# A change to a kernel

A Trainium2 kernel in raw Bass. Each change is traced through the code before it is run; then its result is given, and at the end why.

## The inputs

From the reference program:

~~~python
kernel_name = 'mk_pixart_seq_d1_seqx_r2_222b25'
~~~

The reference program's inputs, by name, type and shape:

~~~text
x: float32 [16, 256, 512]
cond_1024: float32 [16, 512]
ctx_1024: float32 [16, 256, 512]
L0_xcond_ln1_w: float32 [1024, 512]
L0_xcond_ln1_b: float32 [1024]
L0_xcond_ln2_w: float32 [1024, 512]
L0_xcond_ln2_b: float32 [1024]
L0_xcond_ln3_w: float32 [1024, 512]
L0_xcond_ln3_b: float32 [1024]
L0_xcond_qkv_w: float32 [1536, 512]
L0_xcond_sa_out_w: float32 [512, 512]
L0_xcond_q_w: float32 [512, 512]
L0_xcond_k_w: float32 [512, 512]
L0_xcond_v_w: float32 [512, 512]
L0_xcond_ca_out_w: float32 [512, 512]
L0_xcond_ffn_w1: float32 [2048, 512]
L0_xcond_ffn_b1: float32 [2048]
L0_xcond_ffn_w2: float32 [512, 2048]
L0_xcond_ffn_b2: float32 [512]
~~~

## The kernel

This version passes the check below. Parts that the changes do not touch are left out, as marked.

~~~python
from contextlib import ExitStack
import concourse.bass as bass
import numpy as np
from concourse import mybir
F32 = mybir.dt.float32
F32R = mybir.dt.float32r
ACT = mybir.ActivationFunctionType
ALU = mybir.AluOpType
AX = mybir.AxisListType
P = 128
EPS = 1e-5
ROPE_BASE = 10000.0
MATS = "qkvo"
KC = 4
T = 2
LAG = 8
def stage_order(B):
    N = 2 * B
    places = {}
    def put(place, *step):
        places.setdefault(place, []).append(step)
    def weight_rows(place, rows, gap):
        for n, row in enumerate(rows):
            if n < 4:
                put(place, "w_load", *row)
        for n, row in enumerate(rows):
            put(place + gap * (n + 1), "w_split", *row)
            if n + 4 < len(rows):
                put(place + gap * (n + 1), "w_load", *rows[n + 4])
    def layer_rows(layer, m):
        return [(layer, m, c) for c in range(KC)]
    def spread(first, count, units):
        last = {}
        for n, unit in enumerate(units):
            place = first + n * count // len(units)
            put(place, *unit)
            last[unit[:4]] = place
        return last
    def project(m, i, t):
        return [("project", m, i, t, c) for c in range(KC)]
    def turns(last):
        for step, place in last.items():
            put(place + 5, "rope_high", *step[1:])
            put(place + 7, "rope_low", *step[1:])
            put(place + 7, "spill", *step[1:])
    def shares(*stretches):
        last = {}
        for first, count, units in stretches:
            last.update(spread(first, count, units))
        return last
    for i in range(-1, N):
        p, ahead = 48 * i, i + 2
        if 0 <= i < 4:
            n, h = 1 + i // 2, i % 2
            for c in range(KC):
                put(p + 20 if i == 0 else p - 14, "mod_load", n, h, c)
            for k, kind in enumerate(("mod", "mod_copy", "mod_turn", "mod_add")):
                put(p + 30 + k, kind, n, h)
        if ahead < N + 2:
            put(p - 13, "stats", ahead, 0)
            put(p - 5, "stats", ahead, 1)
            put(p - 4, "norm", ahead)
            put(p + 1, "scale", ahead, 0)
            put(p + 5, "scale", ahead, 1)
            x_place = p + (31 if ahead == B else 16)
            for half in range(2):
                put(x_place + 3 * half, "turn_x", ahead, half)
                put(x_place + 2 + 3 * half, "x_high", ahead, half)
                put(x_place + 4 + 3 * half, "x_low", ahead, half)
        if ahead < N:
            if ahead >= B:
                put(p - 10, "ctx_load", ahead)
                put(p + 6, "ctx_split", ahead)
            k, q, v = (project(m, ahead, 0) + project(m, ahead, 1) for m in "kqv")
            if ahead < B:
                turns(shares((p + 29, 6, k[:4]), (p + 45, 7, k[4:])))
                spread(p + 66, 11, v)
            else:
                turns(spread(p + 18, 11, k))
                if ahead == B:
                    spread(p + 45, 7, v)
                else:
                    shares((p + 29, 6, v[:4]), (p + 45, 7, v[4:]))
            turns(spread(p + 52, 14, q))
        if i >= 1:
            put(p + 20, "res_load", i - 1)
            spread(p + 36, 9, [("project", "o", i - 1, t, c) for cs in (range(KC - 1), (KC - 1,)) for t in range(T) for c in cs])
            put(p + 47, "store", i - 1)
        if i == B - 2:
            weight_rows(p + 6, layer_rows(1, "k"), 2)
            weight_rows(p + 30, layer_rows(1, "v"), 2)
            weight_rows(p + 38, layer_rows(1, "q"), 2)
        if i == B:
            weight_rows(p + 45, layer_rows(1, "o"), 2)
        if i == N - 2:
            weight_rows(p - 14, [("ffn", k % (3 * KC), 0) for k in range(KC, 4 * KC)], 4)
    for G in range(2 * N):
        for half in range(2):
            put(24 * G + 12 * half + 10, "max_split", G, half)
            put(24 * G + 12 * half + 19, "max_turn", G, half)
            put(24 * G + 12 * half + 20, "max_copy", G, half)
        if G:
            put(24 * G - 20, "stack", "k", G)
            put(24 * G - 17, "stack", "q", G)
    for quad in range(4 * N):
        place = 3 * (4 * quad + LAG + 5) + 2
        for n, kind in enumerate(("mix", "invert", "divide", "o_split", "o_low")):
            put(place + 2 * n, kind, quad)
    rows = {m: layer_rows(0, m) for m in MATS}
    for c, row in enumerate(rows["o"]):
        put(4 * c + 4, "w_split", *row)
    yield ("pick",)
    for h in range(2):
        yield ("mod_load", 0, h, None)
    for row in rows["k"]:
        yield ("w_load", *row)
    for t in range(T):
        yield ("stats", 0, t)
    yield ("norm", 0)
    for t in range(T):
        yield ("scale", 0, t)
    for h in range(2):
        for kind in ("mod", "mod_copy", "mod_turn", "mod_add"):
            yield (kind, 0, h)
    for half in range(2):
        yield ("turn_x", 0, half)
    def split(m, cs, after=None):
        for c in cs:
            yield ("w_split", *rows[m][c])
            if after:
                yield ("w_load", *rows[after][c])
    def rotated(m, t):
        for kind in ("rope_high", "rope_low", "spill"):
            yield (kind, m, 0, t)
        if t == 0:
            yield ("stack", m, 0)
    yield ("x_high", 0, 0)
    yield ("x_low", 0, 0)
    yield from split("k", (0, 1), "q")
    yield ("x_high", 0, 1)
    yield ("x_low", 0, 1)
    yield from split("k", (2, 3), "q")
    early = [step for place in sorted(places) if place < -24 for step in places.pop(place)]
    turns_of_x = ("turn_x", "x_high", "x_low")
    yield from (step for step in early if step[0] not in turns_of_x)
    yield from project("k", 0, 0)
    yield from split("q", (0, 1), "v")
    yield from rotated("k", 0)
    yield from (step for step in early if step[0] in turns_of_x)
    yield from project("k", 0, 1)
    yield from split("q", (2, 3), "v")
    yield from rotated("k", 1)
    for t in range(T):
        yield from project("q", 0, t)
        yield from split("v", (2 * t, 2 * t + 1), "o")
        yield from rotated("q", t)
    yield ("b1_load",)
    for place in sorted(place for place in places if place < 0):
        yield from places.pop(place)
    for t in range(T):
        yield from project("v", 0, t)
    HEADS = 16 * N
    for n in range(HEADS + LAG + 6):
        for part in range(3):
            if part == 0 and n < HEADS:
                yield ("scores", n)
            if part == 1 and n >= LAG and n - LAG < HEADS:
                yield ("weigh", n - LAG)
            for step in places.pop(3 * n + part, ()):
                yield step
    assert not places, places
    yield ("res_load", N - 1)
    for t in range(T):
        yield from project("o", N - 1, t)
    yield ("store", N - 1)
def block_kernel(nc, x, condT, ctxT, lnT, lnb, attnT, w1T, b1, w2T, b2, cos, sin, pick, ident_in, x1, x2, out):
    B, L, D = x.shape
    H = 2 * pick.shape[1]
    HD = D // H
    HALF = HD // 2
    F = b1.shape[1] * P
    HG = H // 2
    FC = F // P
    ROWS = 3 * HD
    OH = 4
    MROWS = ROWS + 2 * OH
    N_ITEMS = 2 * B
    EARLY = 3 * KC
    order = list(stage_order(B))
    kinds = {}
    nth = {}
    for step in order:
        kinds[step[0]] = kinds.get(step[0], 0) + 1
        nth[step] = kinds[step[0]]
    products, raw_turn = {}, {}
    for step in order:
        if step[0] == "project" and step[4] == KC - 1:
            products[step[1:4]] = len(products) + 1
    ropes = {}
    for m, i, t in products:
        if m in "qk":
            ropes[m, i, t] = len(ropes) + 1
    values, sums = {}, {}
    for m, i, t in products:
        if m == "v":
            values[i, t] = len(values) + 1
        if m == "o":
            sums[i, t] = len(sums) + 1
    NW = 4
    slot_loads, turn = [0] * NW, 0
    for step in order:
        if step[0] == "w_load":
            slot = turn % NW
            turn += 1
        elif step[0] == "mod_load" and step[1]:
            slot = step[3]
        else:
            continue
        slot_loads[slot] += 1
        raw_turn[step] = (slot, slot_loads[slot])
    raw_before, held = {}, {}
    for step in order:
        if step in raw_turn:
            slot = raw_turn[step][0]
            raw_before[step] = held.get(slot)
            held[slot] = step
    bank_users = []
    for step in order:
        if step[0] == "turn_x":
            bank_users.append(step)
        elif (step[0] == "project" and step[4] == 0) or step[0] in ("mod", "mod_turn"):
            bank_users.append(step)
    bank_turn = {step: n for n, step in enumerate(bank_users)}
    NB = 3
    score_users = [step for step in order if step[0] in ("scores", "weigh", "max_turn")]
    score_turn = {step: n for n, step in enumerate(score_users)}
    NS = 4
    with ExitStack() as whole:
        turned = {m: nc.dram_tensor(f"{m}_turned", (2, D, 2, L), F32, kind="Internal").ap() for m in "qk"}
        def sem(name):
            return whole.enter_context(nc.semaphore(name))
        def keep(name, shape, dt=F32):
            return whole.enter_context(nc.sbuf_tensor(name, shape, dt))
        ident = keep("ident", [P, P])
        gb = keep("gb", [P, 3, 2 * KC, B])
        neg_half = keep("neg_half", [P, 4])
        w_hi, w_lo = (keep(f"w_{part}", [P, 4 * KC, D], F32R) for part in ("hi", "lo"))
        xx_hi, xx_lo = (keep(f"xx_{part}", [P, 2, KC, L], F32R) for part in ("hi", "lo"))
        res = keep("res", [P, T, D])
        b1_sb = keep("b1_sb", [P, F // P])
        x_out, b1_in = sem("x_out"), sem("b1_in")
        def hidden_row(k):
            c = k // 2
            if k % 2 == 0:
                return w1T[:, c * P:(c + 1) * P].rearrange("(k p) f -> p k f", p=P)
            return w2T[c * P:(c + 1) * P, :]
        def hidden_view(k, raw):
            return raw.rearrange("p (k f) -> p k f", k=KC) if k % 2 == 0 else raw
        w_split = sem("w_split")
        with ExitStack() as stage:
            def sb(name, shape, dt=F32):
                return stage.enter_context(nc.sbuf_tensor(name, shape, dt))
            w_raw = sb("w_raw", [P, NW, D])
            ln_b = sb("ln_b", [P, 3, 2 * KC])
            cond_sb = sb("cond_sb", [P, (KC + 1) * B])
            cos_sb = sb("cos_sb", [P, L])
            pick_sb = sb("pick_sb", [P, OH])
            sin_sb = sb("sin_sb", [P, 2, L])
            xn = sb("xn", [P, T, D])
            stats = sb("stats", [P, T, 6])
            mv = sb("mv", [P, T, 2])
            rstd_in = sb("rstd_in", [P, T])
            rstd = sb("rstd", [P, T])
            xT = sb("xT", [P, KC, L])
            (x_hi, ctx_hi), (x_lo, ctx_lo) = ([both[:, n, :, :] for n in range(2)] for both in (xx_hi, xx_lo))
            rope_c = [sb(f"rope_c{n}", [P, 2, L]) for n in range(2)]
            rope_s = sb("rope_s", [P, 2, L])
            NT = 2
            rot_hi, rot_lo = (sb(f"rot_{part}", [P, NT, 2, L], F32R) for part in ("hi", "lo"))
            NG = 3
            qT = sb("qT", [MROWS, NG, HG, L], F32R)
            kT = sb("kT", [MROWS, NG, HG, L], F32R)
            NV = 3
            v_sb = [sb(f"v_sb{n}", [P, T, D]) for n in range(NV)]
            neg_max = [sb(f"neg_max{n}", [P, T, HG]) for n in range(2)]
            max_parts = sb("max_parts", [P, T, MROWS])
            NP = 6
            prob = sb("prob", [P, NP, T, L])
            sums_sb = sb("sums_sb", [P, NP, L])
            ones = sb("ones", [P, HD])
            o_sb = sb("o_sb", [P, L])
            o_hi = sb("o_hi", [P, KC, L], F32R)
            o_lo = sb("o_lo", [P, KC, L], F32R)
            def psum(name, n):
                return stage.enter_context(nc.psum_tensor(name, [P, n, 512], F32))
            ps_s = psum("ps_s", NS)
# ... lines 297 to 308 left out
            STACKS = {"q": 2, "k": 3}
# ... lines 310 to 325 left out
            def by_halves(w, row, m):
                if m not in ("q", "k"):
                    return w[:, row, :]
                return w[:, row, :].rearrange("p (s h d) -> p h s d", s=2, d=HALF)
            def bank(step):
                return bank_turn[step] % NB
# ... lines 332 to 348 left out
            def score_bank(step):
                return score_turn[step] % NS
            def scores_left(step):
                n = score_turn[step] - NS
                if n < 0:
                    return None
                old = score_users[n]
                return {"scores": max_done, "weigh": exp_done, "max_turn": maxes_copied}[old[0]], nth[old]
            def sides(m, i):
                if m == "o":
                    return o_hi, o_lo
                if i < B and i % 2 == 0 or B <= i < N_ITEMS and m in "kv" or i == N_ITEMS + 1:
                    return ctx_hi, ctx_lo
                return x_hi, x_lo
            def x_users(i):
                before = i - 2 if i < B or i > N_ITEMS else i - 1
                readers = "qkv" if before < B else "q" if i <= N_ITEMS else "kv"
                return max(products[m, before, t] for m in readers for t in range(T))
            def raw_left(step):
                old = raw_before[step]
                if old is None:
                    return None
                if old[0] == "w_load":
                    return w_split, nth["w_split", *old[1:]]
                return mod_turned, nth["mod_turn", *old[1:3]]
            def x_ready(m, i, c):
                if m == "o":
                    return o_lo_done, KC * i + c + 1
                half = c // 2
                if m in "kv" and i >= B:
                    return ctx_low_done, 2 * (i - B) + half + 1
                return x_low_done, nth["x_low", i, half]
            def last_use(m, layer, c):
                return nth["project", m, layer * B + B - 1, 1, c]
            def rot_free(n):
                m, i, t = list(ropes)[n - 1 - NT]
                return spilled[m][t], 32 * (i + 1)
            def attention_tensor(eng):
                for step in order:
# ... lines 388 to 394 left out
                    if kind == "mod":
# ... lines 396 to 399 left out
                        for c in range(KC):
                            if n:
                                slot, loads = raw_turn["mod_load", n, h, c]
                                eng.wait_ge(raw_in[slot], 16 * loads)
                                row = w_raw[:, slot, :]
                            else:
                                eng.wait_ge(first_in[h][c // 2], 16)
                                row = first_mods[h][c]
# ... lines 408 to 427 left out
                    elif kind == "project":
# ... lines 429 to 435 left out
                        for j, (a, w) in enumerate(((hi, w_hi), (hi, w_lo), (lo, w_hi))):
# ... lines 437 to 440 left out
                            for s in range(2):
                                ins = eng.matmul(ps_g[:, b, s * L:(s + 1) * L], w[:, row, (T * s + t) * P:(T * s + t + 1) * P], a[:, c, :],
                                                 start=c == 0 and j == 0 and s == 0, stop=c == KC - 1 and j == 2, skip_group_check=True)
                        ins.then_inc(product_done if c == KC - 1 else rows_used, 1)
                    elif kind == "scores":
                        n = step[1]
# ... lines 447 to 494 left out
            def attention_scalar(eng):
# ... lines 496 to 502 left out
                for step in order:
                    kind = step[0]
                    if kind == "w_split":
                        layer, m, c = step[1:]
                        slot, loads = raw_turn["w_load", layer, m, c]
                        row = m if layer == "ffn" else MATS.index(m) * KC + c
                        eng.wait_ge(raw_in[slot], 16 * loads)
                        if layer == 1:
                            used = nth["project", m, B - 1, 1, c] - products[m, B - 1, 1]
                            if c == KC - 1:
                                eng.wait_ge(product_done, products[m, B - 1, 1])
                            else:
                                eng.wait_ge(rows_used, used + 1)
                        if layer == "ffn":
                            eng.wait_ge(product_done, products[MATS[m // KC], 2 * B - 1, 1])
                        eng.activation(by_halves(w_hi, row, m), w_raw[:, slot, :], ACT.Copy).then_inc(w_hi_done, 1)
# ... lines 519 to 524 left out
                    elif kind == "turn_x":
# ... lines 526 to 530 left out
                        if i and half == 0:
                            if i < B or i >= N_ITEMS:
                                eng.wait_ge(x_low_done, nth["x_low", i - 1, 1])
                            else:
                                eng.wait_ge(ctx_low_done, 2 * (i - B + 1))
                        eng.wait_ge(x_turned, nth[step])
                        for c in range(2):
                            k = 2 * half + c
                            ins = eng.activation(xT[:, k, :], ps_g[:, bank(step), c * L:(c + 1) * L], ACT.Identity,
                                                 bias=gb[:, layer, KC + k, b:b + 1], scale=gb[:, layer, k, b:b + 1])
                        ins.then_inc(x_full, 1)
                    elif kind == "x_high":
# ... lines 543 to 548 left out
                    elif kind == "ctx_split":
                        i = step[1]
                        eng.wait_ge(ctx_in, 16 * (i - B + 1))
                        before, readers = (i - 1, "kv") if i > B else (i - 2, "qkv")
                        eng.wait_ge(product_done, max(products[m, before, t] for m in readers for t in range(T)))
                        for half in range(2):
# ... lines 555 to 578 left out
                    elif kind == "weigh":
# ... lines 580 to 583 left out
                        eng.activation(prob[:, n % NP, :, :].rearrange("p t l -> p (t l)"), ps_s[:, score_bank(step), :], ACT.Exp,
                                       scale=HD ** -0.5).then_inc(exp_done, 1)
                    elif kind == "invert":
                        quad = step[1]
# ... lines 588 to 591 left out
                        eng.wait_ge(log_done, quad + 1)
                        eng.activation(o_sb[:, :], o_sb[:, :], ACT.Exp, scale=-1.0).then_inc(den_inverted, 1)
                    elif kind == "o_split":
                        quad = step[1]
# ... lines 596 to 600 left out
            def attention_vector(eng):
# ... lines 602 to 604 left out
                for step in order:
                    kind = step[0]
                    if kind == "stats":
                        i, t = step[1:]
                        eng.wait_ge(x_in, 16 * (i + 1))
                        if i:
                            eng.wait_ge(norm_means, T * i)
                        eng.bn_stats(stats[:, t, :], xn[:, t, :]).then_inc(norm_stats, 1)
                    elif kind == "norm":
                        i = step[1]
                        eng.wait_ge(norm_stats, T * (i + 1))
                        if i:
                            eng.wait_ge(x_normed, T * i)
                        for t in range(T):
                            eng.bn_aggr(mv[:, t, :], stats[:, t, :]).then_inc(norm_means, 1)
                        eng.wait_ge(norm_means, T * (i + 1))
                        if i:
                            eng.wait_ge(rstd_done, i)
                        eng.tensor_scalar(rstd_in[:, :], mv[:, :, 1], EPS, None, ALU.add).then_inc(norm_var, 1)
                    elif kind == "scale":
                        i, t = step[1:]
                        eng.wait_ge(rstd_done, i + 1)
                        eng.tensor_scalar(xn[:, t, :], xn[:, t, :], mv[:, t, 0:1], rstd[:, t:t + 1],
                                          ALU.subtract, ALU.mult).then_inc(x_normed, 1)
                    elif kind == "mod_add":
# ... lines 630 to 636 left out
                        for c in range(KC):
                            if c:
                                eng.wait_ge(mod_added, KC * (nth[step] - 1) + c)
                            ins = eng.tensor_tensor(mine, of_chunk[:, c, :, 0:B], mine if c else before, ALU.add)
                            ins.then_inc(mod_added, 1)
                        if h == 0:
                            eng.wait_ge(mod_added, KC * nth[step])
                            eng.tensor_scalar(mine, mine, 1.0, None, ALU.add).then_inc(gb_ready, 1)
                    elif kind == "w_split":
                        layer, m, c = step[1:]
                        slot = raw_turn["w_load", layer, m, c][0]
                        row = m if layer == "ffn" else MATS.index(m) * KC + c
                        eng.wait_ge(w_hi_done, nth[step])
                        eng.tensor_tensor(by_halves(w_lo, row, m), w_raw[:, slot, :], by_halves(w_hi, row, m).bitcast(F32),
# ... lines 651 to 710 left out
            def attention_gpsimd(eng):
                eng.memset(ones[:, :], 1.0).then_inc(ones_set, 1)
                eng.wait_ge(constants_set, 1)
                for step in order:
                    kind = step[0]
                    if kind == "norm":
                        i = step[1]
                        eng.wait_ge(norm_var, i + 1)
# ... lines 719 to 751 left out
            def attention_sync(eng):
                def load_x(i):
                    layer, b = divmod(i, B)
                    if i:
                        eng.wait_ge(x_turned, nth["turn_x", i - 1, 1])
                    if layer:
                        eng.wait_ge(x_out, 16 * (i - B + 1))
                    eng.dma_start(xn[:, :, :], (x, x1, x2)[layer][b].rearrange("(t p) d -> p t d", p=P)).then_inc(x_in, 16)
                load_x(0)
                eng.dma_start(cond_sb[:, 0:KC * B].rearrange("p (c b) -> p c b", b=B), condT.rearrange("(c p) b -> p c b", p=P)).then_inc(small_in["cond"], 16)
                for step in order:
# ... lines 763 to 765 left out
                    elif kind == "mod_load":
                        n, h, c = step[1:]
                        source = lnT[n, :, h * D:(h + 1) * D].rearrange("(c p) d -> p c d", p=P)
                        if n == 0:
                            for part in range(2):
                                row = prob_row[:, 2 * (2 * h + part) * D:2 * (2 * h + part + 1) * D] if 2 * h + part < 3 else sums_row[:, 0:2 * D]
                                eng.dma_start(row.rearrange("p (c d) -> p c d", d=D), source[:, 2 * part:2 * part + 2, :]).then_inc(first_in[h][part], 16)
                            continue
# ... lines 774 to 777 left out
                    elif kind == "w_load":
                        layer, m, c = step[1:]
                        slot = raw_turn[step][0]
                        if left := raw_left(step):
                            eng.wait_ge(*left)
                        if layer == "ffn":
                            eng.dma_start(hidden_view(m, w_raw[:, slot, :]), hidden_row(m)).then_inc(raw_in[slot], 16)
                        else:
                            eng.dma_start(w_raw[:, slot, :],
                                          attnT[layer, MATS.index(m), c * P:(c + 1) * P, :]).then_inc(raw_in[slot], 16)
# ... lines 788 to 803 left out
                    elif kind == "stack":
# ... lines 805 to 810 left out
                        if m == "q":
                            eng.dma_start(qT[0:2 * HD, G % NG, :, :].bitcast(F32),
                                          heads.rearrange("(h d) s l -> (d s) h l", d=HD)).then_inc(stack_in[m][g], 16)
                            eng.dma_start(qT[2 * HD:ROWS, G % NG, :, :].bitcast(F32),
                                          heads[:, 0].rearrange("(h d) l -> d h l", d=HD)).then_inc(stack_in[m][g], 16)
                        else:
                            for s in range(2):
                                eng.dma_start(kT[s:2 * HD:2, G % NG, :, :].bitcast(F32),
# ... lines 819 to 821 left out
                    elif kind == "res_load":
                        i = step[1]
                        layer, b = divmod(i, B)
                        if i:
                            eng.wait_ge(x_out, 16 * i)
                        eng.dma_start(res[:, :, :], (x1 if layer else x)[b].rearrange("(t p) d -> p t d", p=P)).then_inc(res_in, 16)
                    elif kind == "store":
                        i = step[1]
                        layer, b = divmod(i, B)
                        eng.wait_ge(res_added, sums[i, 1])
                        eng.dma_start((x2 if layer else x1)[b].rearrange("(t p) d -> p t d", p=P), res[:, :, :]).then_inc(x_out, 16)
            with nc.Block() as block:
                block.tensor(attention_tensor)
# ... lines 835 to 838 left out
        with ExitStack() as stage:
            def sb(name, shape, dt=F32):
                return stage.enter_context(nc.sbuf_tensor(name, shape, dt))
            U = 4 * P
            UT = U // P
            NU = B * L // U
            PER = U // L
            more_hi, more_lo = (sb(f"f_w_{part}", [P, 2 * FC - 4 * KC, D], F32R) for part in ("hi", "lo"))
            NR = 4
# ... lines 848 to 850 left out
            f_res = sb("f_res", [P, UT, D])
            stats = sb("f_stats", [P, UT, 6])
            mv = sb("f_mv", [P, UT, 2])
            rstd_in = sb("f_rstd_in", [P, UT])
# ... lines 855 to 859 left out
            NH = 2
# ... lines 861 to 863 left out
            ps_y = stage.enter_context(nc.psum_tensor("ps_y", [P, UT, 512], F32))
            ps_h = stage.enter_context(nc.psum_tensor("ps_h", [P, 2, 512], F32))
            ps_x = stage.enter_context(nc.psum_tensor("ps_x", [P, 2, 512], F32))
# ... lines 867 to 876 left out
            def rows_of(which, c):
                k = 2 * c + which - 1
                if k < 4 * KC:
                    return w_hi[:, k, :], w_lo[:, k, :]
                return more_hi[:, k - 4 * KC, :], more_lo[:, k - 4 * KC, :]
            def hidden_order():
                ahead = EARLY
                for n in range(NU * FC + 1):
                    u, c = divmod(n, FC)
                    if u < NU:
                        yield ("up", u, c)
                        if u == 0:
                            while ahead < min(EARLY + 2 * c + 2, 2 * FC):
                                yield ("split", ahead)
                                ahead += 1
                        if u + 1 < NU:
                            if c == FC - KC - 4:
                                yield ("norm", u + 1)
                            if FC - KC - 1 <= c < FC - 1:
                                yield ("turn", u + 1, c - (FC - KC - 1))
# ... lines 897 to 899 left out
            def down_before(a):
                return a - NH + 1
# ... lines 902 to 945 left out
            def downs(a):
                u, c = divmod(a, FC)
                if c == FC - 1:
                    return y_done, UT * (u + 1)
                return down_done, a + 1 - u
            def hidden_scalar(eng):
                for step in hidden:
# ... lines 953 to 957 left out
                    elif step[0] == "turn":
# ... lines 959 to 963 left out
                        for j in range(PER):
                            b = u * PER + j
                            eng.activation(xT[:, j * L:(j + 1) * L], ps_x[:, n % 2, j * L:(j + 1) * L], ACT.Identity,
                                           bias=gb[:, 2, KC + k, b:b + 1], scale=gb[:, 2, k, b:b + 1]).then_inc(fx_full, 1)
                        eng.wait_ge(fx_full, PER * (n + 1))
                        if u >= 2 and k == 0:
# ... lines 970 to 984 left out
            def hidden_vector(eng):
                eng.memset(half_sb[:, :], -0.5).then_inc(half_set, 1)
                for step in hidden:
                    if step[0] == "norm":
                        u = step[1]
                        for j in range(PER):
                            eng.wait_ge(fx_in[j], 16 * u)
                        for t in range(UT):
                            eng.bn_stats(stats[:, t, :], xn[:, t, :]).then_inc(f_stats, 1)
                        eng.wait_ge(f_stats, UT * u)
                        if u > 1:
                            eng.wait_ge(fx_normed, u - 1)
                        for t in range(UT):
                            eng.bn_aggr(mv[:, t, :], stats[:, t, :]).then_inc(f_means, 1)
                        eng.wait_ge(f_means, UT * u)
                        if u > 1:
# ... lines 1001 to 1029 left out
            def hidden_gpsimd(eng):
                def residual(u):
                    for j in range(PER):
                        eng.wait_ge(fres_in[j], 16 * (u + 1))
                    for t in range(UT):
                        eng.tensor_tensor(f_res[:, t, :], f_res[:, t, :], b2_sb[:, :], ALU.add).then_inc(b2_added, 1)
# ... lines 1036 to 1038 left out
                for step in hidden:
                    if step[0] == "norm":
                        u = step[1]
                        eng.wait_ge(f_var, u)
# ... lines 1043 to 1048 left out
                def load(u, dst, loaded):
                    if u == NU - 1:
                        eng.wait_ge(x_out, 16 * N_ITEMS)
                    for j in range(PER):
                        eng.dma_start(dst[:, j * T:(j + 1) * T, :],
                                      x2[u * PER + j].rearrange("(t p) d -> p t d", p=P)).then_inc(loaded[j], 16)
                def load_row(k):
                    n = k - EARLY
                    eng.dma_start(hidden_view(k, raw[n % NR][:, :]), hidden_row(k)).then_inc(fraw_in[n % NR], 16)
# ... lines 1058 to 1085 left out
def rope_tables(length, half):
    inv_freq = (1.0 / np.float32(ROPE_BASE) ** (np.arange(half, dtype=np.float32) / np.float32(half))).astype(np.float32)
    ang = np.arange(length, dtype=np.float32)[None, :] * np.tile(inv_freq, P // half)[:, None]
    cos = np.cos(ang).astype(np.float32)
    sin = np.sin(ang).astype(np.float32)
    return cos, np.stack([-sin, sin], 1)
def kernel(x, cond_1024, ctx_1024, L0_xcond_ln1_w, L0_xcond_ln1_b, L0_xcond_ln2_w, L0_xcond_ln2_b,
# ... lines 1093 to 1097 left out
    B, L, D = a["x"].shape
# ... lines 1099 to 1105 left out
    arrays = {
# ... lines 1107 to 1118 left out
        "pick": np.tile(np.eye(D // (2 * half) // 2, dtype=np.float32), (2, 1)),
# ... lines 1120 to 1123 left out
    ins = [nc.dram_tensor(f"in_{n}", v.shape, mybir.dt.from_np(v.dtype), kind="ExternalInput").ap() for n, v in arrays.items()]
    x1, x2 = (nc.dram_tensor(n, (B, L, D), F32, kind="Internal").ap() for n in ("x_after_self", "x_after_cross"))
    out = nc.dram_tensor("out_y", (B, L, D), F32, kind="ExternalOutput").ap()
# ... lines 1127 to 1130 left out
~~~

## The check

Each version is built for the chip and then run in the instruction-level simulator with its race detector on. The run must end, and the outputs must be finite and agree with the reference within bounds. A version can fail by a data race, a semaphore race, a deadlock, NaN or inf, wrong values, a read of memory that it has not written, or a refusal by the build. The simulator fills memory that was never written with NaN and refuses most reads of bytes that still belong to an earlier tile.

## Change 1, to the kernel above

~~~diff
--- before.py
+++ after.py
@@ -57,12 +57,13 @@
             for k, kind in enumerate(("mod", "mod_copy", "mod_turn", "mod_add")):
                 put(p + 30 + k, kind, n, h)
         if ahead < N + 2:
-            put(p - 13, "stats", ahead, 0)
-            put(p - 5, "stats", ahead, 1)
-            put(p - 4, "norm", ahead)
-            put(p + 1, "scale", ahead, 0)
-            put(p + 5, "scale", ahead, 1)
-            x_place = p + (31 if ahead == B else 16)
+            late = 30 if ahead >= N else 0
+            put(p + late - 13, "stats", ahead, 0)
+            put(p + late - 5, "stats", ahead, 1)
+            put(p + late - 4, "norm", ahead)
+            put(p + late + 1, "scale", ahead, 0)
+            put(p + late + 5, "scale", ahead, 1)
+            x_place = p + late + (31 if ahead == B else 16)
             for half in range(2):
                 put(x_place + 3 * half, "turn_x", ahead, half)
                 put(x_place + 2 + 3 * half, "x_high", ahead, half)
@@ -75,13 +76,18 @@
             if ahead < B:
                 turns(shares((p + 29, 6, k[:4]), (p + 45, 7, k[4:])))
                 spread(p + 66, 11, v)
+            elif ahead == N - 1:
+                turns(shares((p + 18, 8, k[:4]), (p + 50, 10, k[4:])))
+                turns(shares((p + 27, 9, q[:4]), (p + 66, 12, q[4:])))
+                shares((p + 96, 12, v[:4]), (p + 112, 12, v[4:]))
             else:
                 turns(spread(p + 18, 11, k))
                 if ahead == B:
                     spread(p + 45, 7, v)
                 else:
                     shares((p + 29, 6, v[:4]), (p + 45, 7, v[4:]))
-            turns(spread(p + 52, 14, q))
+            if ahead != N - 1:
+                turns(spread(p + 52, 14, q))
         if i >= 1:
             put(p + 20, "res_load", i - 1)
             spread(p + 36, 9, [("project", "o", i - 1, t, c) for cs in (range(KC - 1), (KC - 1,)) for t in range(T) for c in cs])
@@ -93,7 +99,9 @@
         if i == B:
             weight_rows(p + 45, layer_rows(1, "o"), 2)
         if i == N - 2:
-            weight_rows(p - 14, [("ffn", k % (3 * KC), 0) for k in range(KC, 4 * KC)], 4)
+            weight_rows(p + 10, [("ffn", k % (3 * KC), 0) for k in range(KC, 2 * KC)], 4)
+            weight_rows(p + 34, [("ffn", k, 0) for k in range(KC)], 4)
+            weight_rows(p + 76, [("ffn", k, 0) for k in range(2 * KC, 3 * KC)], 4)
     for G in range(2 * N):
         for half in range(2):
             put(24 * G + 12 * half + 10, "max_split", G, half)
~~~

### Trace

**Step 1, the hunks.**
- Hunk 1 moves stats, norm, scale, turn_x, x_high and x_low of items N and N+1 by 30 places. It touches `xn`, `stats`, `mv`, `rstd`, `xT`, `xx_hi`/`xx_lo`, the `ps_g` banks and their counters.
- Hunk 2 re-spreads the k, q and v projections of item N-1. It touches `ps_g` banks, `products`, `ropes`, `values`, spills and `v_sb`.
- Hunk 3 cuts the twelve ffn row loads into three groups in the order k rows, q rows, v rows. It touches `w_raw` slots, `w_hi`/`w_lo` and `w_split`.

No shape or buffer size changes.

**Step 2, a common time line.** Let 0 mean place 48(N-3), the turn i = N-3 whose `ahead` is N-1. Place 48 is i = N-2 and place 96 is i = N-1, where the scores of item N-1 start. All engines walk the same `order`, and indices come from `nth`, `products` and `ropes`, which are rebuilt from it. The danger is a wait that needs a step later in `order`, or a hard-wired assumption about order.

New places for item N-1:
- k t0 at 18, 20, 22, 24, and k t1 at 50, 52, 55, 57.
- q t0 at 27, 29, 31, 33, and q t1 at 66, 69, 72, 75.
- v t0 at 96, 99, 102, 105, and v t1 at 112, 115, 118, 121.
- `turns` puts rope_high at 29 (k0), 38 (q0), 62 (k1) and 80 (q1). Spills follow at 31, 40, 64 and 82.

**Step 3, are the inputs of the earlier q there?** q reads `x_hi` and waits `x_low_done, nth["x_low", i, half]`. For item N-1, x_place is 16, so x_low comes at 20 and 23, and q t0 starts at 27. The previous reader of `x_hi` is q of N-2, whose last unit is at -48+52+12 = 16; x_high(N-1) is at 18. In order. k and v wait `ctx_low_done`, with ctx_split(N-1) at 6, before 18.

**Step 4, is `x_hi` or `ctx_hi` overwritten too soon?** Item N goes to `x_hi`. `x_users(N)` gives before = N-1 and readers "q". x_high(N) now sits at 48+46+2 = 96, after q's last unit at 75. Item N+1 goes to `ctx_hi`, with readers "kv". Its x_high is at 96+46+2 = 144, and the last v unit is at 121. Each awaited product precedes its waiter, and the maximum over both t covers the new mixed product order. At its old place 96+18 = 114, x_high(N+1) would have preceded v's last unit, so the delay belongs with the v move.

**Step 5, `ps_g` banks (NB = 3).** Bank users in order, with start and end:
- q(N-2) t1 11-16, turn_x 16, k0 18-24, turn_x 19, q0 27-33.
- o0 36-42, o1 39-43, k1 50-57, q1 66-75.
- o0 84-90, o1 87-91, turn_x(N) 94, v0 96-105, turn_x(N) 97, v1 112-121.
- o0 132-138, o1 135-139, turn_x(N+1) 142 and 145.

Does any user need a bank whose user three earlier is unfinished in `order`? o0 at 36 needs k0, roped at 29. k1 at 50 needs q0, roped at 38. q1 at 66 needs o0, ended 42. o1 at 87 needs k1, roped at 62. turn_x 94 needs q1, roped at 80. v0 at 96 needs o0, ended 90. turn_x 97 needs o1, ended 91. v1 needs turn_x 94, and o0 at 132 needs v0. turn_x 142 needs v1. Every one is earlier, and the projection open across turn_x 97 holds another bank. The body of `bank_left` is left out; the places admit a consistent wait everywhere.

**Step 6, rope order.** `ropes` is numbered by the last project unit: k0, q0, k1, q1. Here `rope_high` comes five places later and `rope_low` seven, so they keep that order. `rot_free` looks up the tensor two ropes back by name, `spilled[m][t], 32 * (i + 1)`. For k1 this is k0 (spill 31), and for q1 it is q0 (spill 40). Having k and q alternate mixes no spill counters, because each (m, t) has its own `spilled` semaphore.

**Step 7, are spills before stacks?** The stack of G = 2(N-1) is at 76 for k and 79 for q, while q t1 spills only at 82. Does that stack need t1? `rotated` issues stack 0 right after t == 0, and one projected t holds P rows for each s, one head group. So G = 2i + t, and 2(N-1) needs only the spills at 31 and 40. G = 2(N-1)+1 is stacked at 100 and 103, after 64 and 82. The suspected deadlock does not exist. The old readers of the same parity of `turned`, item N-3, have q stacks at -17 and 7, ahead of 40.

**Step 8, late v.** The last v unit is at 121. The first weigh of item N-1 is also at 121 and is yielded before it. The visible scalar weigh reads only `ps_s` and writes `prob`. The step named mix for quad 4(N-1) is at 3(16(N-1)+13)+2, relative 137, sixteen places after v ends. The v slot's prior tenant, N-4, has its last mix at 29. The tensor bodies of weigh and mix are left out, but `places` separates v from mix clearly.

**Step 9, ffn rows.** Loads come at 58, 82 and 124, with splits at 62-74, 86-98 and 128-140. Guard: `products[MATS[m // KC], 2 * B - 1, 1]`. Rows 4-7 give k (done 57), rows 0-3 q (done 75), rows 8-11 v (done 121). Each split group follows its product. The union is still rows 0-11, each once. The source is `hidden_row(m)` from the row number itself, so permuted order does not change content. Slots come from `raw_turn`, and each load waits on `raw_left`, the earlier split of that slot. The `w_lo` write follows `w_hi_done, nth[step]`.

**Step 10, moved norm.** For item N: stats 65 and 73, norm 74, scale 79 and 83, turn_x 94 and 97. For N+1: stats 113 and 121, norm 122, scale 127 and 131, turn_x 142 and 145. load_x(N+1) waits turn_x(N,1) at 97, before stats at 113. Its trigger line is left out. Its `x_out` wait asks for item B+1, stored long before. turn_x(N) writes `xT` after `x_low_done` of N-1 at 23.

**Step 11, does everything get emitted?** The loop covers places up to 48N+41. The latest moved step is x_low(N+1,1), at relative 149 = 48N+5. `assert not places` holds. The `rows_used` formula assumes no other product ends in between, but it concerns item B-1 in layer 0 only, whose places are unchanged.

**Step 12, weighing.** No wait points forward and no overwrite precedes its reader. The riskiest access is the ffn and x_high(N+1) overwriting of v's operands while v is now so late; `product_done` against `products["v", N-1, 1]` closes it. What remains is the left-out engine bodies. The forecast is a pass.

Verdict before the run: it passes the check (chance of passing: 88 in 100).

### Result

The version passed the check.

## Why change 1 passed

A near version deadlocked:

~~~text
DeadlockException: Deadlock detected!
simulate(): machine quiescent with 9 timeline(s) still parked — deadlock:
  Core 0: PE waits for DVE, DVE waits for SP, SP waits for PE.
  Core 0: PE is stuck at I-12973 (Matmult, kernel.py:480): max_done (Sem164) is 502 and must be >= 503. DVE I-21115 (TensorReduce, kernel.py:702) would add 1, but comes 2 instructions after I-21112, where DVE is stuck; 9 more instructions would add to it.
  Core 0: DVE is stuck at I-21112 (EventSemaphore, just before kernel.py:620): x_in (Sem113) is 528 and must be >= 544. SP I-25224 (DMACopy, kernel.py:767) would add 16, but comes 1 instruction after I-25223, where SP is stuck.
[cut]
~~~

From that version to this one:

~~~diff
--- before.py
+++ after.py
@@ -58,5 +58,5 @@
                 put(p + 30 + k, kind, n, h)
         if ahead < N + 2:
-            late = {N: 52, N + 1: 28}.get(ahead, 0)
+            late = 30 if ahead >= N else 0
             put(p + late - 13, "stats", ahead, 0)
             put(p + late - 5, "stats", ahead, 1)
~~~

The easiest place to break is between items N and N+1. DVE runs its steps in `order`, and `stats` waits `x_in, 16 * (i + 1)`. SP's `load_x(i)` first waits `x_turned, nth["turn_x", i - 1, 1]`. So `turn_x` of item N, half 1, must be done on PE before `stats` of item N+1 can run on DVE, and where PE, before it gets there, needs DVE work that stands behind that `stats` wait, it must also come before that `stats` in `order`. This rule is the code's.

With 0 at place 48(N-3), `late = 30 if ahead >= N else 0` shifts both items equally. It puts that `turn_x` at 97 and the first `stats` of N+1 at 113, sixteen places later.

The near version's `{N: 52, N + 1: 28}` put them at 119 and 111, which is backwards. The message agrees: DVE I-21112 needs `x_in` 544 = 16 · 34, the load for item 33. SP is stuck at I-25223, one instruction before its DMACopy I-25224. PE is stuck at I-12973 because `max_done` is 502 and the add comes from DVE's I-21115, behind the stuck wait. From the printed `load_x`, SP likely waits for item 32's `turn_x`, which PE has not reached. That closes the circle, with N = 32 inferred.

Any unequal delay that moves N later by over sixteen places more than N+1 reverses the pair.

On a chip. No chip run of this version is shown, and a pass in the simulator leaves that open.

The trace in hindsight. The forecast was right. Step 10 decided it: it set `turn_x(N,1)` at 97 against `stats` at 113, the pair the near version reversed. Step 12 ranked the overwriting of v's operands as riskiest; the near run failed at step 10's pair instead. Its `product_done` wait is printed for the ffn split but left out for `x_high`. Step 5 rested on the left-out `bank_left`, step 8 on the tensor bodies of `weigh` and `mix`, and step 10 on the left-out trigger for `load_x`. The pass settles these in the simulator for this shape only.

To carry over. When software-pipeline stages of consecutive items are delayed by different amounts, check each single-buffer reload: where the engine that frees the buffer needs, before it gets there, work that stands behind the in-order engine's first wait for item i+1, the step that frees the buffer for item i must stay ahead of that wait in the shared order.
